# A change to a kernel

A Trainium2 kernel in raw Bass. Each change is traced through the code before it is run; then its result is given, and at the end why.

## The inputs

From the reference program:

~~~python
kernel_name = 'mk_decoder_postln_d2_seqx_r8_3a3897'
~~~

The reference program's inputs, by name, type and shape:

~~~text
x: float32 [32, 128, 128]
ctx_1024: float32 [32, 77, 128]
mask_Bx1x1xS2_if1: int32 [32, 1, 1, 77]
L0_attn_w_q: float32 [16, 64, 128]
L0_attn_w_k: float32 [16, 64, 128]
L0_attn_w_v: float32 [16, 64, 128]
L0_attn_w_o: float32 [128, 1024]
L0_xattn_Wq: float32 [128, 128]
L0_xattn_bq: float32 [128]
L0_xattn_Wk: float32 [128, 128]
L0_xattn_bk: float32 [128]
L0_xattn_Wv: float32 [128, 128]
L0_xattn_bv: float32 [128]
L0_xattn_Wo: float32 [128, 128]
L0_xattn_bo: float32 [128]
L0_xattn_w1: float32 [64, 3]
L0_xattn_b1: float32 [64]
L0_xattn_w2: float32 [64, 64]
L0_xattn_b2: float32 [64]
L0_xattn_w3: float32 [1, 64]
L0_xattn_b3: float32 [1]
L0_ffn_router_w: float32 [8, 128]
L0_ffn_expert_weights: float32 [8, 128, 128]
L1_attn_in_proj_w: float32 [512, 128]
L1_attn_conv_w: float32 [256, 1, 4]
L1_attn_conv_b: float32 [256]
L1_attn_x_proj_w: float32 [96, 256]
L1_attn_dt_proj_w: float32 [256, 64]
L1_attn_dt_proj_b: float32 [256]
L1_attn_A_log: float32 [256, 16]
L1_attn_D: float32 [256]
L1_attn_out_proj_w: float32 [128, 256]
L1_xattn_Wv: float32 [8, 8]
L1_xattn_Wk: float32 [8, 8]
L1_xattn_Wq: float32 [8, 8]
L1_xattn_Wo: float32 [128, 128]
L1_xattn_bo: float32 [128]
L1_ffn_gate_w: float32 [8, 128]
L1_ffn_w1: float32 [8, 128, 128]
L1_ffn_b1: float32 [8, 128]
L1_ffn_w2: float32 [8, 128, 128]
L1_ffn_b2: float32 [8, 128]
L1_ffn_w3: float32 [8, 128, 128]
L1_ffn_b3: float32 [8, 128]
L1_ffn_sw1: float32 [256, 128]
L1_ffn_sw2: float32 [256, 128]
L1_ffn_sw3: float32 [128, 256]
~~~

## The kernel

This version passes the check below. Parts that the changes do not touch are left out, as marked.

~~~python
from contextlib import ExitStack
import concourse.bass as bass
from concourse import mybir
F32 = mybir.dt.float32
BF16 = mybir.dt.bfloat16
I32 = mybir.dt.int32
ALU = mybir.AluOpType
ACT = mybir.ActivationFunctionType
X = mybir.AxisListType.X
P = 128
B = 32
G = 4
NG = B // G
W = G * P
SC = 77
EPS = 1e-5
AH, AD = 16, 64
XH, XD = 16, 8
E = 8
DI, NS, DR, KC = 256, 16, 64, 4
LOG_T_MIN, LOG_T_MAX = -2.302585092994046, 2.302585092994046
def stage_memory(nc, memory):
    return lambda name, shape, dtype=F32: memory.enter_context(nc.sbuf_tensor(name, shape, dtype))
class Core:
    pass
def ones_credit(engine, pairs):
    for semaphore, count in pairs:
        engine.sem_inc(semaphore, count)
def tail_dve_variance(c, dve, n):
    dve.wait_ge(c.xs_loaded, (n + 1) * 16)
    dve.tensor_tensor(c.resid[:, :, :], c.y_bank[:, :].rearrange("p (j d) -> p j d", j=G), c.xs[:, :, :],
                      ALU.add).then_inc(c.resid_done, 1)
    dve.drain()
    for j in range(G):
        dve.bn_stats(c.bn[:, j, :], c.resid[:, j, :])
    dve.drain()
    for j in range(G):
        dve.bn_aggr(c.meanvar[:, j, :], c.bn[:, j, :])
    dve.drain()
    dve.tensor_scalar(c.var_eps[:, :], c.meanvar[:, :, 1], EPS, None, ALU.add).then_inc(c.var_done, 1)
def tail_dve_norm(c, dve, n):
    dve.wait_ge(c.rstd_done, n + 1)
    dve.wait_ge(c.y_stored, (n + 1) * 16)
    if not c.last:
        dve.wait_ge(c.y_transposed, n + 1)
    for j in range(G):
        last = dve.tensor_scalar(c.ys[:, j, :], c.resid[:, j, :], c.meanvar[:, j, 0:1], c.rstd[:, j:j + 1],
                                 ALU.subtract, ALU.mult)
    last.then_inc(c.y_normed, 1)
def tail_dve(c, dve, n):
    tail_dve_variance(c, dve, n)
    tail_dve_norm(c, dve, n)
def tail_pool(c, pool, n):
    pool.wait_ge(c.var_done, n + 1)
    pool.tensor_tensor(c.rstd[:, :], c.var_eps[:, :], c.w["minus_half"][:, :], ALU.pow).then_inc(c.rstd_done, 1)
def tail_pe(c, pe, n, bank):
    if c.last:
        return
    pe.wait_ge(c.y_normed, n + 1)
    for j in range(G):
        last = pe.transpose(bank[:, j * P:(j + 1) * P], c.ys[:, j, :], c.w["ident"][:, :])
    last.then_inc(c.y_transposed, 1)
def tail_act(c, act, n, bank):
    if c.last:
        return
    act.wait_ge(c.y_transposed, n + 2)
    act.wait_ge(c.yT_stored, (n + 1) * 16)
    act.activation(c.yTs[:, :], bank[:, :], ACT.Copy).then_inc(c.yT_copied, 1)
def load_xT(c, sp, n, g, source_T, with_ctx=False):
# ... lines 70 to 90 left out
def sp_stage(c, sp):
    n0 = c.n0
    source, source_T, target, target_T = ends_of(c)
    load_xT(c, sp, n0, 0, source_T)
    load_xs(c, sp, n0, 0, source)
    with sp.Fori(0, NG - 1) as g:
        load_xT(c, sp, g + n0 + 1, g + 1, source_T)
        load_xs(c, sp, g + n0 + 1, g + 1, source)
        store_x(c, sp, g + n0, g, target, target_T)
    store_x(c, sp, n0 + NG - 1, NG - 1, target, target_T)
    all_stored(c, sp)
def sp_stage_ahead(c, sp, with_ctx):
    n0 = c.n0
    source, source_T, target, target_T = ends_of(c)
    load_xT(c, sp, n0, 0, source_T, with_ctx)
    load_xT(c, sp, n0 + 1, 1, source_T, with_ctx)
    load_xs(c, sp, n0, 0, source)
    with sp.Fori(0, NG - 2) as g:
        load_xT(c, sp, g + n0 + 2, g + 2, source_T, with_ctx)
        load_xs(c, sp, g + n0 + 1, g + 1, source)
        store_x(c, sp, g + n0, g, target, target_T)
    load_xs(c, sp, n0 + NG - 1, NG - 1, source)
    store_x(c, sp, n0 + NG - 2, NG - 2, target, target_T)
    store_x(c, sp, n0 + NG - 1, NG - 1, target, target_T)
    all_stored(c, sp)
def causal_attention(c, nc, stage):
    n0 = c.n0
    NQ = AH // 4
    CH = 6
    sem, bank = c.sem, c.bank
    memory = ExitStack()
    sb = stage_memory(nc, memory)
# ... lines 123 to 125 left out
    probs = sb("probs", [P, 4, 4, P])
# ... lines 127 to 143 left out
        def _(sp):
            sp_stage(c, sp)
        @block.gpsimd
        def _(pool):
            with pool.Fori(0, NG) as g:
                tail_pool(c, pool, g + n0)
            pool.wait_ge(c.late_loaded, c.late_count)
# ... lines 151 to 307 left out
def cross_attention(c, nc, stage):
    n0 = c.n0
    tempered = stage == 1
    w = {k[3:]: v for k, v in c.w.items() if k.startswith("x0_" if tempered else "x1_")}
    NC = 4
    HC = XH // NC
    QF = HC * XD
# ... lines 315 to 320 left out
    sem, bank = c.sem, c.bank
    memory = ExitStack()
    sb = stage_memory(nc, memory)
    pre = f"s{stage}_"
# ... lines 325 to 329 left out
    probs = sb(pre + "probs", [P, G, XH, SC])
# ... lines 331 to 340 left out
    scores_done, shift_done = sem(pre + "scores_done"), sem(pre + "shift_done")
    probs_done, pv_done = sem(pre + "probs_done"), sem(pre + "pv_done")
    normed, sum_inverted = sem(pre + "normed"), sem(pre + "sum_inverted")
    outT_copied, out_done = sem(pre + "outT_copied"), sem(pre + "out_done")
    zeros_set, mask_ready = sem(pre + "zeros_set"), sem(pre + "mask_ready")
    if tempered:
        SCALE = XD ** -0.5
# ... lines 348 to 359 left out
        inv_t_ready, scaled = sem(pre + "inv_t_ready"), sem(pre + "scaled")
        v_bias = w["bv"]
    else:
        SCALE = float(P) ** -0.5
# ... lines 364 to 376 left out
    def run(fori, ahead, middle):
        ahead(0, None, None, 0)
        middle(0, None, NA)
        ahead(1, 0, None, NA + NM)
        start, step = 2 * NA + NM, T + NM + NA
        with fori(0, NG - 2) as r:
            middle(r + 1, r, start + r * step)
            ahead(r + 2, r + 1, r, start + r * step + (T + NM))
        start = start + (NG - 2) * step
        middle(NG - 1, NG - 2, start)
        ahead(None, NG - 1, NG - 2, None)
        middle(None, NG - 1, start + T + NM)
        ahead(None, None, NG - 1, None)
    with nc.Block() as block:
        @block.sync
        def _(sp):
            if not tempered:
                sp.dma_start(mask_int[:, :], c.dram["mask"]).then_inc(mask_loaded, 16)
            sp_stage_ahead(c, sp, with_ctx=True)
# ... lines 396 to 410 left out
            def scale(b, j):
                if j == 0:
                    pool.wait_ge(inv_t_ready, b + 1)
                pool.wait_ge(pv_done, (b * G + (j + 1)) * NC)
                pool.tensor_tensor(probs[:, j, :, :], raw[:, j, :, :],
                                   inv_t[:, j, :].unsqueeze(2).broadcast_to([P, XH, SC]),
                                   ALU.mult).then_inc(scaled, 1)
# ... lines 418 to 453 left out
        def _(pe):
# ... lines 455 to 498 left out
            def temperature_layer(g, k, base, order):
# ... lines 500 to 506 left out
                else:
                    pe.wait_ge(ring_free, base + order.index(f"mlp{k - 1}") + 3)
                    rows, weight, source = ((64, w["w1"], feats), (P, w["w2"], hidden1), (P, w["w3"], hidden2))[k - 1]
# ... lines 510 to 561 left out
        def _(act):
            def first_exp(g, j):
                act.wait_ge(shift_done, g * G + (j + 2))
                act.wait_ge(sums_done, g * G + (j + 1))
                for power in (1, 2):
                    act.activation(exp1[:, j % 2, power - 1, :, :], raw[:, j, :, :], ACT.Exp,
                                   scale=power * SCALE).then_inc(exp1_done, 1)
# ... lines 569 to 576 left out
            def copy_queries(g, source, base):
                act.wait_ge(scores_done, g * G + 4)
                bias = w["bq"] if tempered else None
                for q in range(NC):
                    rows = slice(q * QF, (q + 1) * QF)
                    last = act.activation(q_quad[rows, q, :], source[rows, :], ACT.Identity,
                                          bias=bias[rows, 0:1] if tempered else 0.0)
# ... lines 584 to 613 left out
            def temperature_layer(g, k, base, order):
# ... lines 615 to 617 left out
                out, rows, func, bias = ((feats, 3, ACT.Identity, w["feat_bias"]), (hidden1, 64, ACT.Gelu, w["b1"]),
# ... lines 619 to 657 left out
        def _(dve):
# ... lines 659 to 686 left out
            def invert_sum(b, j):
                dve.wait_ge(probs_done, b * G + (j + 5))
                dve.tensor_reduce(row_sum[:, j, :], probs[:, j, :, :], X, ALU.add)
                dve.drain()
                dve.reciprocal(row_inv[:, j, :], row_sum[:, j, :]).then_inc(sum_inverted, 1)
            def ahead(g, b, tail, base):
                if tail is not None:
                    dve.wait_ge(out_done, tail * G + (G + 2))
# ... lines 695 to 715 left out
            if tempered:
                ones_credit(dve, [(sums_done, 2), (scaled, 4)])
            else:
                dve.wait_ge(mask_loaded, 16)
                dve.tensor_scalar(key_bias[:, :, :].rearrange("p b t -> p (b t)"), mask_int[:, :], 0, -1e20,
# ... lines 721 to 811 stand in the diff
                        for j in range(G):
                            last = pe.matmul(c.y_bank[:, j * P:(j + 1) * P], scaled[:, e % R, j * P:(j + 1) * P],
                                             c.w["e_experts"][:, e, :], start=False,
                                             stop=(e == E - 1 and j == G - 1))
# ... lines 816 to 861 stand in the diff
    sem, bank = c.sem, c.bank
    memory = ExitStack()
# ... lines 864 to 896 stand in the diff
                    rhs, w_h, w_gate = c.xTs[:, :], c.w["f_sw1"][:, s, :], c.w["f_sw2"][:, s, :]
                else:
                    e = s - NSH
                    rhs, w_h, w_gate = scaled[:, e % 2, :], c.w["f_w1"][:, e, :], c.w["f_w3"][:, e, :]
                    pe.wait_ge(scaled_done, g * E + (e + 1))
                pe.wait_ge(hidden_done, n + 1)
                pe.matmul(h_bank[s % 2][:, :], w_h, rhs, start=True, stop=True).then_inc(h_done, 1)
                pe.wait_ge(product_done, n + 1)
                pe.matmul(gate_bank[s % 2][:, :], w_gate, rhs, start=True, stop=True).then_inc(gate_done, 1)
            def outer(g, s):
                n = g * NI + s
# ... lines 908 to 949 stand in the diff
                    act.wait_ge(product_done, n + 1)
                    bias = c.w["f_b1"][:, s - NSH:s - NSH + 1] if s >= NSH else 0.0
                    act.activation(hidden[:, s % 2, :], h_bank[s % 2][:, :], ACT.Silu, bias=bias)\
                        .then_inc(hidden_done, 1)
                    if s >= NSH:
# ... lines 955 to 961 stand in the diff
                e = s - NSH
                dve.wait_ge(w_done, g * E + (e + 1))
                dve.wait_ge(gate_done, g * NI + (s + 1))
                dve.scalar_tensor_tensor(scaled[:, e % 2, :], w_bank[e % 2][:, :], 0.0, c.xTs[:, :],
                                         ALU.max, ALU.mult).then_inc(scaled_done, 1)
            def mask(g, s):
                e = s - NSH
                dve.wait_ge(gate_copied, g * E + (e + 1))
                dve.scalar_tensor_tensor(gate[:, s % 2, :], w_bank[e % 2][:, :], 0.0, gate[:, s % 2, :],
                                         ALU.is_ge, ALU.mult).then_inc(masked, 1)
            def multiply(g, s):
                n = g * NI + s
# ... lines 974 to 1005 stand in the diff
    sem, bank = c.sem, c.bank
    memory = ExitStack()
    sb = stage_memory(nc, memory)
    TD = DI // P
    U = NS * TD
    R, RD, RC = 4, 8, 4
    L = P + 1
    BC = 2 * NS
# ... lines 1014 to 1016 left out
    padded = sb("m_padded", [P, TD, G, P + KC - 1])
    conv, u = sb("m_conv", [P, TD, W]), sb("m_u", [P, TD, W])
    z, gate = sb("m_z", [P, TD, W]), sb("m_gate", [P, TD, W])
# ... lines 1020 to 1026 stand in the diff
    minus_a, diagonal = sb("m_minus_a", [P, TD, NS]), sb("m_diagonal", [P, TD, P])
    decay, drive = sb("m_decay", [P, RD, G * L]), sb("m_drive", [P, R, G * L])
    state = sb("m_state", [P, R, G * L])
    c_wide = sb("m_c_wide", [P, RC, W])
    read = sb("m_read", [P, R, W])
    y = sb("m_y", [P, TD, W])
    zeros_set, a_exp, setup_done = sem("m_zeros_set"), sem("m_a_exp"), sem("m_setup_done")
    ring_done, ring_free = sem("m_ring_done"), sem("m_ring_free")
    conv_done, gate_done, u_done = sem("m_conv_done"), sem("m_gate_done"), sem("m_u_done")
# ... lines 1036 to 1041 left out
    read_done, summed, y_ready = sem("m_read_done"), sem("m_summed"), sem("m_y_ready")
    out_done = sem("m_out_done")
    b_bank, c_bank = [bank(0), bank(1)], bank(2)
# ... lines 1045 to 1051 left out
    def run(fori, front, group, tail):
        front(0)
        group(0, 1, None)
        with fori(0, NG - 2) as r:
            group(r + 1, r + 2, r)
        group(NG - 1, None, NG - 2)
        tail(NG - 1)
    with nc.Block() as block:
        @block.sync
        def _(sp):
            sp_stage_ahead(c, sp, with_ctx=False)
        @block.gpsimd
        def _(pool):
# ... lines 1065 to 1068 left out
            def group(g, h, tail):
                for m in range(U):
                    n = m // TD
                    pool.wait_ge(scanned, g * U + (m + 1 + RD))
                    pool.wait_ge(c_copied, g * NS + (n + 2))
                    pool.wait_ge(summed, g * U + (m + 1))
                    pool.tensor_tensor(by_sequence(read[:, m % R, :]), unit(state, m % R),
                                       by_sequence(c_wide[:, n % RC, :]), ALU.mult).then_inc(read_done, 1)
                    if m == 5 and tail is not None:
                        tail_pool(c, pool, tail + n0)
                    if m == 28 and h is not None:
                        add_linear(h)
            for buffer in (padded, decay, drive, dt_in, parts):
                last = pool.memset(buffer[:], 0.0)
            last.then_inc(zeros_set, 1)
            run(pool.Fori, add_linear, group, lambda g: tail_pool(c, pool, g + n0))
        @block.tensor
        def _(pe):
            def entry(h, name, products):
                pe.wait_ge(ring_free, number(h, name) + 1)
                out = ring_bank[ENTRIES.index(name) % 2]
                for i, (rows, weights, operand) in enumerate(products):
                    last = pe.matmul(out[0:rows, :], weights, operand, start=(i == 0), stop=(i == len(products) - 1))
                    if name == "dt" and i == 0:
                        last.then_inc(c.xTs_used, 1)
                last.then_inc(ring_done, 1)
            def front_step(h, n):
                if n == 0:
                    pe.wait_ge(c.xTs_loaded, (h + n0 + 1) * 16)
# ... lines 1098 to 1107 left out
                if n == 9:
                    pe.wait_ge(ring_free, number(h, "dt") + 3)
                for t in range(TD):
                    if n == 9 + t:
# ... lines 1112 to 1122 stand in the diff
                pe.wait_ge(c.resid_done, g + n0 + 1)
                if not c.last:
                    pe.wait_ge(c.yT_copied, g + n0 + 1)
                for j in range(G):
# ... lines 1127 to 1129 left out
                last.then_inc(out_done, 1)
# ... lines 1131 to 1133 left out
            def group(g, h, tail):
# ... lines 1135 to 1144 left out
                for n in range(NS):
# ... lines 1146 to 1149 left out
                    for t in range(TD):
                        m = n * TD + t
                        pe.wait_ge(read_done, g * U + (m + 1 + 2 * R))
                        pe.matmul(sum_bank[t][:, :], c.w["ident"][:, :], read[:, m % R, :],
                                  start=False, stop=(n == NS - 1)).then_inc(summed, 1)
# ... lines 1155 to 1160 left out
            def tail(g):
# ... lines 1162 to 1167 left out
        def _(act):
# ... lines 1169 to 1171 left out
            def front_step(h, n):
                if n == 3:
                    for t in range(TD):
                        src = taken(h, f"in{t}")
                        act.activation(conv[:, t, :], src[:, :], ACT.Identity, scale=c.w["m_conv"][:, t, KC - 1:KC],
                                       bias=c.w["m_conv_bias"][:, t:t + 1])
# ... lines 1178 to 1191 left out
                if n == 13:
                    for t in range(TD):
                        src = taken(h, f"delta{t}")
                        bias = c.w["m_dt_bias"][:, t:t + 1]
# ... lines 1196 to 1218 left out
            def group(g, h, tail):
                act.wait_ge(delta_done, g + 1)
                for n in range(NS):
                    for t in range(TD):
                        m = n * TD + t
                        act.wait_ge(scanned, g * U + (m + 1))
                        act.activation(unit(decay, m % RD), by_sequence(delta[:, t, :]), ACT.Exp,
                                       scale=minus_a[:, t, n:n + 1]).then_inc(decay_done, 1)
# ... lines 1227 to 1246 left out
        def _(dve):
            def tap(h, k, t):
# ... lines 1249 to 1253 left out
                weight = c.w["m_conv"][:, t, first:first + 1]
# ... lines 1255 to 1296 left out
            def gated_output(g):
                for t in range(TD):
                    dve.wait_ge(summed, g * U + (U - TD + t + 5))
                    if t == 0:
                        dve.wait_ge(gate_done, g + 2)
                        dve.wait_ge(out_done, g + 1)
                    dve.tensor_tensor(y[:, t, :], sum_bank[t][:, :], gate[:, t, :], ALU.mult).then_inc(y_ready, 1)
            def tail_step(g, m):
                if m == 0:
                    gated_output(g)
                if m == 5:
                    dve.wait_ge(out_done, g + 2)
# ... lines 1309 to 1316 left out
            def group(g, h, tail):
# ... lines 1318 to 1329 left out
                    make_du(h)
            def tail(g):
                for m in range(U):
                    tail_step(g, m)
# ... lines 1334 to 1355 stand in the diff
    "f_sw1": ([P, 2, P], F32), "f_sw2": ([P, 2, P], F32), "f_sw3": ([P, 2, P], F32),
    "ones_row": ([1, P], F32), "head_of": ([P, XH], F32),
    "own_head": ([P, 4], F32),
    "x0_wq": ([P, P], F32), "x0_wk": ([P, P], F32), "x0_wv": ([P, P], F32), "x0_wo": ([P, P], F32),
# ... lines 1360 to 1366 left out
def decoder(nc, dram, out, stages=(0, 1, 2, 3, 4, 5)):
# ... lines 1368 to 1372 left out
    c.sem = nc.alloc_semaphore
    c.sb = lambda name, shape, dtype=F32: nc.alloc_sbuf_tensor(name, shape, dtype)
    psum = nc.alloc_psum_tensor("psum", [P, 8, 512], F32)
    c.psum = psum
    c.bank = lambda i: psum[:, i, :]
    c.y_bank = c.bank(7)
# ... lines 1379 to 1384 stand in the diff
    c.xT_all = c.sb("xT_all", [P, B * P])
    c.xs = c.sb("xs", [P, G, P])
    c.xTs = c.sb("xTs", [P, W])
    c.ctxTs = c.sb("ctxTs", [P, G * SC])
# ... lines 1389 to 1398 left out
    c.resid_done = c.sem("resid_done")
    c.var_done, c.rstd_done = c.sem("var_done"), c.sem("rstd_done")
    c.y_normed, c.y_transposed = c.sem("y_normed"), c.sem("y_transposed")
    c.y_stored, c.yT_copied, c.yT_stored = c.sem("y_stored"), c.sem("yT_copied"), c.sem("yT_stored")
    c.xs_loaded, c.xTs_loaded, c.xTs_used = c.sem("xs_loaded"), c.sem("xTs_loaded"), c.sem("xTs_used")
    c.ctx_loaded = c.sem("ctx_loaded")
    with nc.Block() as block:
        @block.sync
        def _(sp):
            ones_credit(sp, [(c.resid_done, 1), (c.y_stored, 16), (c.yT_stored, 16), (c.y_transposed, 1),
                             (c.yT_copied, 1), (c.xTs_used, 1)])
            for name in KEPT + EARLY:
                sp.dma_start(c.w[name][:], dram[name]).then_inc(c.early_loaded, 16)
            sp.wait_ge(c.early_loaded, 16 * len(KEPT + EARLY))
        @block.gpsimd
        def _(pool):
            pool.memset(c.zeros16[:, :], 0.0)
            for name in late:
                pool.dma_start(c.w[name][:], dram[name]).then_inc(c.late_loaded, 16)
            if stages[0] != 0:
                pool.wait_ge(c.late_loaded, c.late_count)
        @block.vector
# ... lines 1421 to 1426 stand in the diff
        c.last = stage == stages[-1]
        c.n0 = stages.index(stage) * NG
        c.ctx0 = sum(x in (1, 4) for x in stages[:stages.index(stage)]) * NG
# ... lines 1430 to 1449 left out
def layouts(a):
    import numpy as np
    f32 = np.float32
    token = np.arange(P)
    d = {
# ... lines 1455 to 1462 left out
        "a_wo": a["L0_attn_w_o"].T.reshape(8, P, P).transpose(1, 0, 2),
        "earlier": np.broadcast_to(np.arange(E)[None, :] < np.arange(E)[:, None], (P, E, E)).astype(f32),
        "e_router": a["L0_ffn_router_w"].T, "e_experts": a["L0_ffn_expert_weights"].transpose(1, 0, 2),
# ... lines 1466 to 1472 stand in the diff
        "f_router": a["L1_ffn_gate_w"].T, "f_w1": a["L1_ffn_w1"].transpose(2, 0, 1),
        "f_w2": a["L1_ffn_w2"].transpose(2, 0, 1), "f_w3": a["L1_ffn_w3"].transpose(2, 0, 1),
        "f_b1": a["L1_ffn_b1"].T, "f_b2": a["L1_ffn_b2"].T, "f_b3": a["L1_ffn_b3"].T,
# ... lines 1476 to 1509 left out
~~~

## The check

Each version is built for the chip and then run in the instruction-level simulator with its race detector on. The run must end, and the outputs must be finite and agree with the reference within bounds. A version can fail by a data race, a semaphore race, a deadlock, NaN or inf, wrong values, a read of memory that it has not written, or a refusal by the build. The simulator fills memory that was never written with NaN and refuses most reads of bytes that still belong to an earlier tile.

## Change 1, to the kernel above

~~~diff
--- before.py
+++ after.py
@@ -721,91 +721,137 @@
                                   ALU.is_equal, ALU.mult).then_inc(mask_ready, 1)
             run(dve.Fori, ahead, middle)
     memory.close()
-class Router:
-    def __init__(self, c, sb, sem, pre, weight):
-        self.c, self.weight = c, weight
-        self.shifted, self.probs = sb(pre + "r_shifted", [P, G, E]), sb(pre + "r_probs", [P, G, E])
-        self.rank, self.chosen = sb(pre + "r_rank", [P, G, E]), sb(pre + "r_chosen", [P, G, E])
-        self.w = sb(pre + "r_w", [P, G, E])
-        self.best, self.total, self.inverse = (sb(pre + "r_" + x, [P, G]) for x in ("best", "total", "inverse"))
-        self.above, self.equal = sb(pre + "r_above", [P, G, E, E]), sb(pre + "r_equal", [P, G, E, E])
-        self.logits_done, self.shift_done = sem(pre + "logits_done"), sem(pre + "r_shift_done")
-        self.exp_done, self.routed = sem(pre + "r_exp_done"), sem(pre + "routed")
-    def pe(self, pe, g, bank):
-        for j in range(G):
-            last = pe.matmul(bank[:, j * E:(j + 1) * E], self.c.xTs[:, j * P:(j + 1) * P], self.weight[:, :],
-                             start=True, stop=True)
-        last.then_inc(self.logits_done, 1)
-    def act(self, act, g):
-        act.wait_ge(self.shift_done, g + 1)
-        act.activation(self.probs[:, :, :], self.shifted[:, :, :], ACT.Exp).then_inc(self.exp_done, 1)
-    def dve(self, dve, g, bank):
-        dve.wait_ge(self.logits_done, g + 1)
-        logits = bank[:, 0:G * E].rearrange("p (j e) -> p j e", j=G)
-        wide = [P, G, E]
-        dve.tensor_reduce(self.best[:, :], logits, X, ALU.max)
-        dve.drain()
-        dve.tensor_tensor(self.shifted[:, :, :], logits, self.best[:, :].unsqueeze(2).broadcast_to(wide),
-                          ALU.subtract).then_inc(self.shift_done, 1)
-        dve.wait_ge(self.exp_done, g + 1)
-        dve.tensor_reduce(self.total[:, :], self.probs[:, :, :], X, ALU.add)
-        dve.drain()
-        dve.reciprocal(self.inverse[:, :], self.total[:, :])
-        dve.drain()
-        dve.tensor_tensor(self.probs[:, :, :], self.probs[:, :, :],
-                          self.inverse[:, :].unsqueeze(2).broadcast_to(wide), ALU.mult)
-        dve.drain()
-        other = self.probs[:, :, :].unsqueeze(2).broadcast_to([P, G, E, E])
-        own = self.probs[:, :, :].unsqueeze(3).broadcast_to([P, G, E, E])
-        dve.tensor_tensor(self.above[:, :, :, :], other, own, ALU.is_gt)
-        dve.tensor_tensor(self.equal[:, :, :, :], other, own, ALU.is_equal)
-        dve.drain()
-        dve.tensor_tensor(self.equal[:, :, :, :], self.equal[:, :, :, :],
-                          self.c.w["earlier"][:, :, :].unsqueeze(1).broadcast_to([P, G, E, E]), ALU.mult)
-        dve.drain()
-        dve.tensor_tensor(self.above[:, :, :, :], self.above[:, :, :, :], self.equal[:, :, :, :], ALU.add)
-        dve.drain()
-        dve.tensor_reduce(self.rank[:, :, :], self.above[:, :, :, :], X, ALU.add)
-        dve.drain()
-        dve.tensor_scalar(self.chosen[:, :, :], self.rank[:, :, :], 1.5, None, ALU.is_lt)
-        dve.drain()
-def broadcast_weight(c, pe, out, router, e):
-    for j in range(G):
-        last = pe.matmul(out[:, j * P:(j + 1) * P], router.w[:, j, e:e + 1].broadcast_to([P, P]),
-                         c.w["ident"][:, :], start=True, stop=True)
-    return last
+def route(c, nc, pre, weight, wT, finish):
+    memory = ExitStack()
+    sb = stage_memory(nc, memory)
+    sem = lambda name: c.sem(pre + name)
+    wide, square = [P, B, E], [P, B, E, E]
+    shifted, probs, chosen = sb(pre + "shifted", wide), sb(pre + "probs", wide), sb(pre + "chosen", wide)
+    best, total, inverse = (sb(pre + name, [P, B]) for name in ("best", "total", "inverse"))
+    above, equal, rank = sb(pre + "above", square), sb(pre + "equal", square), sb(pre + "rank", wide)
+    w, rest = sb(pre + "w", wide), sb(pre + "rest", wide)
+    parts = sb(pre + "parts", [P, B, P], BF16)
+    logits_done, shift_done, exp_done = sem("logits_done"), sem("shift_done"), sem("exp_done")
+    zeros_set, split, turned, copied = sem("zeros_set"), sem("split"), sem("turned"), sem("copied")
+    logits = c.bank(0)[:, 0:B * E].rearrange("p (b e) -> p b e", b=B)
+    with nc.Block() as block:
+        @block.gpsimd
+        def _(pool):
+            pool.memset(parts[:], 0.0).then_inc(zeros_set, 1)
+        @block.tensor
+        def _(pe):
+            for b in range(B):
+                last = pe.matmul(c.bank(0)[:, b * E:(b + 1) * E], c.xT_all[:, b * P:(b + 1) * P], weight[:, :],
+                                 start=True, stop=True)
+            last.then_inc(logits_done, 1)
+            pe.wait_ge(split, 1)
+            for g in range(NG):
+                if g >= 2:
+                    pe.wait_ge(copied, g - 1)
+                for j in range(G):
+                    last = pe.matmul(c.bank(1 + g % 2)[:, j * P:(j + 1) * P], parts[:, g * G + j, :],
+                                     c.ident16[:, :], start=True, stop=True)
+                last.then_inc(turned, 1)
+        @block.scalar
+        def _(act):
+            act.wait_ge(shift_done, 1)
+            act.activation(probs[:, :, :], shifted[:, :, :], ACT.Exp).then_inc(exp_done, 1)
+            for g in range(NG):
+                act.wait_ge(turned, g + 1)
+                act.activation(wT[:, g * W:(g + 1) * W], c.bank(1 + g % 2)[:, :], ACT.Copy).then_inc(copied, 1)
+        @block.vector
+        def _(dve):
+            dve.wait_ge(logits_done, 1)
+            dve.tensor_reduce(best[:, :], logits, X, ALU.max)
+            dve.drain()
+            dve.tensor_tensor(shifted[:, :, :], logits, best[:, :].unsqueeze(2).broadcast_to(wide),
+                              ALU.subtract).then_inc(shift_done, 1)
+            dve.wait_ge(exp_done, 1)
+            dve.tensor_reduce(total[:, :], probs[:, :, :], X, ALU.add)
+            dve.drain()
+            dve.reciprocal(inverse[:, :], total[:, :])
+            dve.drain()
+            dve.tensor_tensor(probs[:, :, :], probs[:, :, :], inverse[:, :].unsqueeze(2).broadcast_to(wide), ALU.mult)
+            dve.drain()
+            other = probs[:, :, :].unsqueeze(2).broadcast_to(square)
+            own = probs[:, :, :].unsqueeze(3).broadcast_to(square)
+            dve.tensor_tensor(above[:], other, own, ALU.is_gt)
+            dve.tensor_tensor(equal[:], other, own, ALU.is_equal)
+            dve.drain()
+            dve.tensor_tensor(equal[:], equal[:], c.w["earlier"][:, :, :].unsqueeze(1).broadcast_to(square), ALU.mult)
+            dve.drain()
+            dve.tensor_tensor(above[:], above[:], equal[:], ALU.add)
+            dve.drain()
+            dve.tensor_reduce(rank[:, :, :], above[:], X, ALU.add)
+            dve.drain()
+            dve.tensor_scalar(chosen[:, :, :], rank[:, :, :], 1.5, None, ALU.is_lt)
+            dve.drain()
+            dve.tensor_tensor(w[:, :, :], probs[:, :, :], chosen[:, :, :], ALU.mult)
+            dve.drain()
+            finish(dve, probs, chosen, w, total, inverse, shifted)
+            high, mid, low = (parts[:, :, i * 32:i * 32 + E] for i in range(3))
+            dve.wait_ge(zeros_set, 1)
+            dve.tensor_copy(high, w[:, :, :])
+            dve.drain()
+            dve.tensor_tensor(rest[:, :, :], w[:, :, :], high, ALU.subtract)
+            dve.drain()
+            dve.tensor_copy(mid, rest[:, :, :])
+            dve.drain()
+            dve.tensor_tensor(low, rest[:, :, :], mid, ALU.subtract).then_inc(split, 1)
+    memory.close()
+def broadcast_weight(c, pe, out, wT, g, e):
+    return pe.matmul(out[:, :], c.part_rows[:, e:e + 1].broadcast_to([P, P]), wT[:, bass.ds(g * W, W)],
+                     start=True, stop=True)
 def linear_experts(c, nc, stage):
     n0 = c.n0
     sem, bank = c.sem, c.bank
     memory = ExitStack()
     sb = stage_memory(nc, memory)
     R = 4
-    router = Router(c, sb, sem, "e_", c.w["e_router"])
+    wT = sb("e_wT", [P, B * P], BF16)
+    bias = sb("e_bias", [P, B])
     scaled = sb("e_scaled", [P, R, W])
-    top_sum = sb("e_top_sum", [P, G])
-    probs_w, bias = sb("e_probs_w", [P, G, E]), sb("e_bias", [P, G])
     w_done, scaled_done, used = sem("e_w_done"), sem("e_scaled_done"), sem("e_used")
+    bias_added = sem("e_bias_added")
     w_bank = [bank(1), bank(2)]
+    def finish(dve, probs, chosen, w, top_sum, inverse, scratch):
+        dve.tensor_reduce(top_sum[:, :], w[:, :, :], X, ALU.add)
+        dve.drain()
+        dve.tensor_scalar(top_sum[:, :], top_sum[:, :], 1e-6, None, ALU.add)
+        dve.drain()
+        dve.reciprocal(inverse[:, :], top_sum[:, :])
+        dve.drain()
+        dve.tensor_tensor(w[:, :, :], w[:, :, :], inverse[:, :].unsqueeze(2).broadcast_to([P, B, E]), ALU.mult)
+        dve.drain()
+        dve.tensor_tensor(scratch[:, :, :], probs[:, :, :], w[:, :, :], ALU.mult)
+        dve.drain()
+        dve.tensor_reduce(bias[:, :], scratch[:, :, :], X, ALU.add)
+    route(c, nc, "e_r_", c.w["e_router"], wT, finish)
+    def run(fori, group, after):
+        group(0, None)
+        with fori(0, NG - 1) as r:
+            group(r + 1, r)
+        after(NG - 1)
     with nc.Block() as block:
         @block.sync
         def _(sp):
-            sp_stage(c, sp)
+            sp_stage_ahead(c, sp, with_ctx=False)
         @block.gpsimd
         def _(pool):
-            with pool.Fori(0, NG) as g:
-                tail_pool(c, pool, g + n0)
+            def group(g, tail):
+                if tail is not None:
+                    tail_pool(c, pool, tail + n0)
+            run(pool.Fori, group, lambda g: tail_pool(c, pool, g + n0))
         @block.tensor
         def _(pe):
-            with pe.Fori(0, NG) as g:
-                pe.wait_ge(c.xTs_loaded, (g + n0 + 1) * 16)
-                router.pe(pe, g, bank(0))
-                pe.wait_ge(c.resid_done, g + n0 + 1)
-                pe.matmul(c.y_bank[:, :], c.ident16[:, :], c.zeros16[:, :], start=True, stop=False)
-                pe.wait_ge(router.routed, g + 1)
+            def group(g, tail):
                 for s in range(E + 2):
                     if s < E:
                         pe.wait_ge(scaled_done, g * E + (s + 1))
-                        broadcast_weight(c, pe, w_bank[s % 2], router, s).then_inc(w_done, 1)
+                        broadcast_weight(c, pe, w_bank[s % 2], wT, g, s).then_inc(w_done, 1)
+                    if s == 2:
+                        pe.wait_ge(c.resid_done, g + n0 + 1)
+                        pe.matmul(c.y_bank[:, :], c.ident16[:, :], c.zeros16[:, :], start=True, stop=False)
                     if s >= 2:
                         e = s - 2
                         pe.wait_ge(scaled_done, g * E + (e + 3))
@@ -816,46 +862,53 @@
                             if e == E - 1 and j == 0:
                                 last.then_inc(c.xTs_used, 1)
                         last.then_inc(used, 1)
+                    if s == 7 and tail is not None:
+                        turn(tail)
+            def turn(g):
+                if not c.last:
+                    pe.wait_ge(c.yT_copied, g + n0 + 1)
                 tail_pe(c, pe, g + n0, bank(3))
+            run(pe.Fori, group, turn)
         @block.scalar
         def _(act):
-            with act.Fori(0, NG) as g:
-                router.act(act, g)
-                tail_act(c, act, g + n0, bank(3))
+            def group(g, tail):
+                if tail is not None:
+                    tail_act(c, act, tail + n0, bank(3))
+            run(act.Fori, group, lambda g: tail_act(c, act, g + n0, bank(3)))
         @block.vector
         def _(dve):
+            def scale(g, e):
+                dve.wait_ge(w_done, g * E + (e + 1))
+                dve.wait_ge(used, g * E + (e + 1))
+                if e == 0:
+                    dve.wait_ge(c.xTs_loaded, (g + n0 + 1) * 16)
+                dve.tensor_tensor(scaled[:, e % R, :], w_bank[e % 2][:, :], c.xTs[:, :], ALU.mult)\
+                    .then_inc(scaled_done, 1)
+            def add_bias(g):
+                dve.wait_ge(c.xs_loaded, (g + n0 + 1) * 16)
+                dve.tensor_tensor(c.xs[:, :, :], c.xs[:, :, :],
+                                  bias[:, bass.ds(g * G, G)].unsqueeze(2).broadcast_to([P, G, P]), ALU.add)\
+                    .then_inc(bias_added, 1)
+            def variance(g):
+                dve.wait_ge(used, g * E + (E + R))
+                dve.wait_ge(bias_added, g + 1)
+                tail_dve_variance(c, dve, g + n0)
+            def group(g, tail):
+                scale(g, 0)
+                scale(g, 1)
+                if tail is not None:
+                    variance(tail)
+                for e in range(2, E):
+                    scale(g, e)
+                    if e == 4 and tail is not None:
+                        tail_dve_norm(c, dve, tail + n0)
+                    if e == 6:
+                        add_bias(g)
+            def after(g):
+                variance(g)
+                tail_dve_norm(c, dve, g + n0)
             ones_credit(dve, [(scaled_done, 2), (used, R)])
-            with dve.Fori(0, NG) as g:
-                wide = [P, G, E]
-                router.dve(dve, g, bank(0))
-                dve.tensor_tensor(router.w[:, :, :], router.probs[:, :, :], router.chosen[:, :, :], ALU.mult)
-                dve.drain()
-                dve.tensor_reduce(top_sum[:, :], router.w[:, :, :], X, ALU.add)
-                dve.drain()
-                dve.tensor_scalar(top_sum[:, :], top_sum[:, :], 1e-6, None, ALU.add)
-                dve.drain()
-                dve.reciprocal(router.inverse[:, :], top_sum[:, :])
-                dve.drain()
-                dve.tensor_tensor(router.w[:, :, :], router.w[:, :, :],
-                                  router.inverse[:, :].unsqueeze(2).broadcast_to(wide), ALU.mult)\
-                    .then_inc(router.routed, 1)
-                dve.drain()
-                dve.tensor_tensor(probs_w[:, :, :], router.probs[:, :, :], router.w[:, :, :], ALU.mult)
-                for e in range(E):
-                    dve.wait_ge(w_done, g * E + (e + 1))
-                    dve.wait_ge(used, g * E + (e + 1))
-                    if e == 0:
-                        dve.wait_ge(c.xTs_loaded, (g + n0 + 1) * 16)
-                    dve.tensor_tensor(scaled[:, e % R, :], w_bank[e % 2][:, :], c.xTs[:, :], ALU.mult)\
-                        .then_inc(scaled_done, 1)
-                dve.tensor_reduce(bias[:, :], probs_w[:, :, :], X, ALU.add)
-                dve.drain()
-                dve.wait_ge(c.xs_loaded, (g + n0 + 1) * 16)
-                for j in range(G):
-                    dve.tensor_scalar(c.xs[:, j, :], c.xs[:, j, :], bias[:, j:j + 1], None, ALU.add)
-                dve.drain()
-                dve.wait_ge(used, g * E + (E + R))
-                tail_dve(c, dve, g + n0)
+            run(dve.Fori, group, after)
     memory.close()
 def gated_experts(c, nc, stage):
     n0 = c.n0
@@ -864,33 +917,58 @@
     sb = stage_memory(nc, memory)
     NSH = 2
     NI = NSH + E
-    router = Router(c, sb, sem, "f_", c.w["f_router"])
+    wT = sb("f_wT", [P, B * P], BF16)
     scaled = sb("f_scaled", [P, 2, W])
     hidden = sb("f_hidden", [P, 2, W])
     gate = sb("f_gate", [P, 2, W])
     product = sb("f_product", [P, 2, W])
+    expert_sum = sb("f_expert_sum", [P, 2, W])
+    no_sum = sb("f_no_sum", [P, W])
     w_done, scaled_done = sem("f_w_done"), sem("f_scaled_done")
     h_done, gate_done, hidden_done = sem("f_h_done"), sem("f_gate_done"), sem("f_hidden_done")
     gate_copied, masked, out_done = sem("f_gate_copied"), sem("f_masked"), sem("f_out_done")
-    product_done, summed = sem("f_product_done"), sem("f_summed")
-    router_bank, out_bank = bank(0), bank(5)
+    product_done, shared_summed, added, y_done = sem("f_product_done"), sem("f_shared_summed"), sem("f_added"), sem("f_y_done")
+    out_bank = bank(5)
     w_bank, h_bank, gate_bank = [bank(1), bank(2)], [bank(3), bank(6)], [bank(4), bank(0)]
+    def finish(dve, probs, chosen, w, total, inverse, scratch):
+        dve.scalar_tensor_tensor(w[:, :, :], chosen[:, :, :], -1.0, w[:, :, :], ALU.add, ALU.add)
+        dve.drain()
+    route(c, nc, "f_r_", c.w["f_router"], wT, finish)
+    def run(fori, group, after):
+        group(0, None)
+        with fori(0, NG - 1) as r:
+            group(r + 1, r)
+        after(NG - 1)
     with nc.Block() as block:
         @block.sync
         def _(sp):
-            sp_stage(c, sp)
+            sp_stage_ahead(c, sp, with_ctx=False)
         @block.gpsimd
         def _(pool):
-            with pool.Fori(0, NG) as g:
-                tail_pool(c, pool, g + n0)
+            def add(g, e):
+                pool.wait_ge(product_done, g * NI + (NSH + e + 3))
+                if e == 0:
+                    pool.wait_ge(y_done, g + 1)
+                    former = no_sum[:, :]
+                else:
+                    pool.wait_ge(added, g * E + (e + 2))
+                    former = expert_sum[:, (e - 1) % 2, :]
+                pool.tensor_tensor(expert_sum[:, e % 2, :], former, product[:, (NSH + e) % 2, :], ALU.add)\
+                    .then_inc(added, 1)
+            def group(g, tail):
+                for e in range(E):
+                    add(g, e)
+                    if e == 0 and tail is not None:
+                        tail_pool(c, pool, tail + n0)
+            pool.memset(no_sum[:, :], 0.0)
+            pool.drain()
+            run(pool.Fori, group, lambda g: tail_pool(c, pool, g + n0))
         @block.tensor
         def _(pe):
             def weight(g, s):
                 e = s - NSH
-                if e == 0:
-                    pe.wait_ge(router.routed, g + 1)
                 pe.wait_ge(masked, g * E + (e + 1))
-                broadcast_weight(c, pe, w_bank[e % 2], router, e).then_inc(w_done, 1)
+                broadcast_weight(c, pe, w_bank[e % 2], wT, g, e).then_inc(w_done, 1)
             def inner(g, s):
                 n = g * NI + s
                 if s < NSH:
@@ -908,42 +986,42 @@
                 pe.wait_ge(hidden_done, n + 3)
                 pe.wait_ge(product_done, n + 2)
                 pe.matmul(out_bank[:, :], c.w["f_w2"][:, s - NSH, :], hidden[:, s % 2, :],
-                          start=True, stop=True).then_inc(out_done, 1)
-            def accumulate(g, s):
-                n = g * NI + s
-                pe.wait_ge(product_done, n + 3)
+                                 start=True, stop=True).then_inc(out_done, 1)
+            def accumulate_shared(g, s):
+                pe.wait_ge(product_done, g * NI + (s + 3))
                 if s == 0:
                     pe.wait_ge(c.resid_done, g + n0 + 1)
                     pe.matmul(c.y_bank[:, :], c.ident16[:, :], c.zeros16[:, :], start=True, stop=False)
-                rhs = c.w["f_sw3"][:, s, :] if s < NSH else c.w["ident"][:, :]
                 for j in range(G):
-                    last = pe.matmul(c.y_bank[:, j * P:(j + 1) * P], product[:, s % 2, j * P:(j + 1) * P], rhs,
-                                     start=False, stop=(s == NI - 1 and j == G - 1))
-                    if s == NI - 2 and j == 0:
-                        last.then_inc(c.xTs_used, 1)
-                last.then_inc(summed, 1)
-            with pe.Fori(0, NG) as g:
+                    last = pe.matmul(c.y_bank[:, j * P:(j + 1) * P], product[:, s % 2, j * P:(j + 1) * P],
+                                     c.w["f_sw3"][:, s, :], start=False, stop=False)
+                last.then_inc(shared_summed, 1)
+            def accumulate_experts(g):
+                pe.wait_ge(added, g * E + (E + 2))
+                for j in range(G):
+                    last = pe.matmul(c.y_bank[:, j * P:(j + 1) * P],
+                                     expert_sum[:, (E - 1) % 2, j * P:(j + 1) * P], c.w["ident"][:, :],
+                                     start=False, stop=(j == G - 1))
+                last.then_inc(y_done, 1)
+            def group(g, tail):
                 pe.wait_ge(c.xTs_loaded, (g + n0 + 1) * 16)
-                pe.wait_ge(product_done, g * NI + 2)
-                router.pe(pe, g, router_bank)
-                for s in range(NI + 2):
+                for s in range(NI + 1):
                     if s < NI:
-                        if s == 1:
-                            pe.wait_ge(router.shift_done, g + 1)
                         inner(g, s)
+                    if s == 0 and tail is not None:
+                        accumulate_experts(tail)
                     if NSH <= s + 1 < NI:
                         weight(g, s + 1)
                     if NSH <= s - 1 < NI:
                         outer(g, s - 1)
-                    if s >= 2:
-                        accumulate(g, s - 2)
-                if not c.last:
-                    tail_pe(c, pe, g + n0, out_bank)
+                    if 2 <= s < NSH + 2:
+                        accumulate_shared(g, s - 2)
+                    if s == NI - 1:
+                        pe.sem_inc(c.xTs_used, 1)
+            run(pe.Fori, group, accumulate_experts)
         @block.scalar
         def _(act):
-            ones_credit(act, [(hidden_done, 2)])
-            with act.Fori(0, NG) as g:
-                router.act(act, g)
+            def group(g, tail):
                 for s in range(NI):
                     n = g * NI + s
                     act.wait_ge(h_done, n + 1)
@@ -955,7 +1033,9 @@
                         act.wait_ge(gate_done, n + 3)
                         act.activation(gate[:, s % 2, :], gate_bank[s % 2][:, :], ACT.Identity,
                                        bias=c.w["f_b3"][:, s - NSH:s - NSH + 1]).then_inc(gate_copied, 1)
-                tail_act(c, act, g + n0, out_bank)
+            ones_credit(act, [(hidden_done, 2)])
+            act.preload_act_table(ACT.Silu)
+            run(act.Fori, group, lambda g: None)
         @block.vector
         def _(dve):
             def scale(g, s):
@@ -974,32 +1054,39 @@
                 if s < NSH:
                     dve.wait_ge(hidden_done, n + 3)
                     dve.wait_ge(gate_done, n + 3)
-                    dve.wait_ge(summed, n + 1)
+                    dve.wait_ge(added, g * E + (s + 1))
                     dve.tensor_tensor(product[:, s % 2, :], gate_bank[s % 2][:, :], hidden[:, s % 2, :],
                                       ALU.mult).then_inc(product_done, 1)
                     return
                 e = s - NSH
                 dve.wait_ge(masked, g * E + (e + 3))
                 dve.wait_ge(out_done, g * E + (e + 1))
-                dve.wait_ge(summed, n + 1)
+                if e < 2:
+                    dve.wait_ge(shared_summed, g * NSH + (e + 1))
+                else:
+                    dve.wait_ge(added, g * E + (e + 1))
                 dve.scalar_tensor_tensor(product[:, s % 2, :], out_bank[:, :], c.w["f_b2"][:, e:e + 1],
                                          gate[:, s % 2, :], ALU.add, ALU.mult).then_inc(product_done, 1)
-            ones_credit(dve, [(gate_done, 2), (masked, 2), (product_done, 2), (summed, 2)])
-            with dve.Fori(0, NG) as g:
-                router.dve(dve, g, router_bank)
-                dve.tensor_tensor(router.w[:, :, :], router.probs[:, :, :], router.chosen[:, :, :], ALU.mult)
-                dve.drain()
-                dve.scalar_tensor_tensor(router.w[:, :, :], router.chosen[:, :, :], -1.0, router.w[:, :, :],
-                                         ALU.add, ALU.add).then_inc(router.routed, 1)
+            def variance(g):
+                dve.wait_ge(y_done, g + 2)
+                tail_dve_variance(c, dve, g + n0)
+            def group(g, tail):
                 for s in range(NI + 1):
                     if s > NSH:
                         mask(g, s - 1)
                     if NSH <= s + 1 < NI:
                         scale(g, s + 1)
+                    if s == 1 and tail is not None:
+                        variance(tail)
                     if s >= 1:
                         multiply(g, s - 1)
-                dve.wait_ge(summed, g * NI + (NI + 2))
-                tail_dve(c, dve, g + n0)
+                    if s == 4 and tail is not None:
+                        tail_dve_norm(c, dve, tail + n0)
+            def after(g):
+                variance(g)
+                tail_dve_norm(c, dve, g + n0)
+            ones_credit(dve, [(gate_done, 2), (masked, 2), (product_done, 2), (added, 2), (y_done, 1)])
+            run(dve.Fori, group, after)
     memory.close()
 def mamba(c, nc, stage):
     n0 = c.n0
@@ -1020,7 +1107,7 @@
     dt_in = sb("m_dt_in", [P, W])
     bc, rest, rest2 = sb("m_bc", [3 * BC, W]), sb("m_rest", [3 * BC, W]), sb("m_rest2", [3 * BC, W])
     high, mid = sb("m_high", [3 * BC, W], BF16), sb("m_mid", [3 * BC, W], BF16)
-    parts, part_rows = sb("m_parts", [P, W], BF16), sb("m_part_rows", [P, BC], BF16)
+    parts = sb("m_parts", [P, W], BF16)
     exp_v, one_plus, lost = sb("m_exp_v", [P, TD, W]), sb("m_one_plus", [P, TD, W]), sb("m_lost", [P, TD, W])
     positive, log_part = sb("m_positive", [P, TD, W]), sb("m_log", [P, TD, W])
     delta, du = sb("m_delta", [P, TD, W]), sb("m_du", [P, TD, W])
@@ -1112,11 +1199,11 @@
                         entry(h, f"delta{t}", [(P, c.w["m_dt"][:, t * P:(t + 1) * P], dt_in[:, :])])
             def broadcast_b(g, n):
                 pe.wait_ge(drive_done, (g * NS + n + 1) * 2)
-                pe.matmul(b_bank[n % 2][:, :], part_rows[:, n:n + 1].broadcast_to([P, P]), parts[:, :],
+                pe.matmul(b_bank[n % 2][:, :], c.part_rows[:, n:n + 1].broadcast_to([P, P]), parts[:, :],
                           start=True, stop=True).then_inc(b_done, 1)
             def broadcast_c(g, n):
                 pe.wait_ge(c_copied, g * NS + (n + 1))
-                pe.matmul(c_bank[:, :], part_rows[:, NS + n:NS + n + 1].broadcast_to([P, P]), parts[:, :],
+                pe.matmul(c_bank[:, :], c.part_rows[:, NS + n:NS + n + 1].broadcast_to([P, P]), parts[:, :],
                           start=True, stop=True).then_inc(c_done, 1)
             def project_out(g):
                 pe.wait_ge(y_ready, g * TD + 4)
@@ -1334,22 +1421,22 @@
             dve.wait_ge(a_exp, 1)
             dve.tensor_scalar(minus_a[:, :, :], minus_a[:, :, :], -1.0, None, ALU.mult)
             for t in range(TD):
-                dve.tensor_scalar(diagonal[:, t, :], c.w["ident"][:, :], c.w["m_d"][:, t:t + 1], None, ALU.mult)
-            dve.tensor_copy(part_rows[:, :], c.w["m_part_rows"][:, :]).then_inc(setup_done, 1)
+                last = dve.tensor_scalar(diagonal[:, t, :], c.w["ident"][:, :], c.w["m_d"][:, t:t + 1], None, ALU.mult)
+            last.then_inc(setup_done, 1)
             dve.wait_ge(zeros_set, 1)
             ones_credit(dve, [(drive_done, 4), (scanned, RD), (read_done, 2 * R), (summed, 4), (y_ready, 2), (out_done, 1),
                               (decay_done, 1), (c_done, 1)])
             run(dve.Fori, front, group, tail)
     memory.close()
-KEPT = ["ident", "minus_half"]
+KEPT = ["ident", "part_rows", "minus_half"]
 EARLY = ["causal", "a_wq", "a_wk", "a_wv", "a_wo"]
 WEIGHTS = {
-    "ident": ([P, P], F32), "causal": ([P, P], F32), "minus_half": ([P, G], F32),
+    "ident": ([P, P], F32), "part_rows": ([P, 2 * NS], F32), "causal": ([P, P], F32), "minus_half": ([P, G], F32),
     "a_wq": ([P, AH * AD], F32), "a_wk": ([P, AH * AD], F32), "a_wv": ([P, AH * AD], F32),
     "a_wo": ([P, 8, P], F32),
     "earlier": ([P, E, E], F32), "e_router": ([P, E], F32), "e_experts": ([P, E, P], F32),
     "m_in": ([P, 2 * DI], F32), "m_conv": ([P, 2, KC], F32), "m_conv_bias": ([P, 2], F32),
-    "m_x_proj": ([P, 2, DR + 6 * NS], F32), "m_part_rows": ([P, 2 * NS], F32), "m_dt": ([P, DI], F32), "m_dt_bias": ([P, 2], F32),
+    "m_x_proj": ([P, 2, DR + 6 * NS], F32), "m_dt": ([P, DI], F32), "m_dt_bias": ([P, 2], F32),
     "m_a_log": ([P, 2, NS], F32), "m_d": ([P, 2], F32), "m_out": ([P, 2, P], F32),
     "f_router": ([P, E], F32), "f_w1": ([P, E, P], F32), "f_w2": ([P, E, P], F32), "f_w3": ([P, E, P], F32),
     "f_b1": ([P, E], F32), "f_b2": ([P, E], F32), "f_b3": ([P, E], F32),
@@ -1379,6 +1466,7 @@
     early_memory = ExitStack()
     late = [name for name in WEIGHTS if name not in EARLY + KEPT]
     c.w = {name: c.sb("w_" + name, *WEIGHTS[name]) for name in KEPT + late}
+    c.part_rows = c.sb("part_rows16", [P, 2 * NS], BF16)
     c.ident16, c.zeros16, c.causal16 = (c.sb(name, [P, n], BF16) for name, n in
                                         (("ident16", P), ("zeros16", W), ("causal16", W)))
     c.x_all = c.sb("x_all", [P, B, P])
@@ -1421,6 +1509,7 @@
         def _(dve):
             dve.wait_ge(c.early_loaded, 16 * len(KEPT + EARLY))
             dve.tensor_copy(c.ident16[:, :], c.w["ident"][:, :])
+            dve.tensor_copy(c.part_rows[:, :], c.w["part_rows"][:, :])
             dve.tensor_copy(c.causal16[:, :].rearrange("p (m t) -> p m t", m=G),
                             c.w["causal"][:, :].unsqueeze(1).broadcast_to([P, G, P]))
     for stage in stages:
@@ -1466,7 +1555,7 @@
         "m_in": a["L1_attn_in_proj_w"].T, "m_conv": by_block(a["L1_attn_conv_w"][:, 0, :]),
         "m_conv_bias": by_block(a["L1_attn_conv_b"]),
         "m_x_proj": by_block(np.concatenate([a["L1_attn_x_proj_w"].T] + [a["L1_attn_x_proj_w"][DR:].T] * 2, 1)),
-        "m_part_rows": ((token[:, None] % (2 * NS) == np.arange(2 * NS)[None, :]) & (token[:, None] < 6 * NS)).astype(f32),
+        "part_rows": ((token[:, None] % (2 * NS) == np.arange(2 * NS)[None, :]) & (token[:, None] < 6 * NS)).astype(f32),
         "m_dt": np.concatenate([a["L1_attn_dt_proj_w"].T, np.zeros((P - DR, DI), f32)]),
         "m_dt_bias": by_block(a["L1_attn_dt_proj_b"]), "m_a_log": by_block(a["L1_attn_A_log"]),
         "m_d": by_block(a["L1_attn_D"]), "m_out": by_block(a["L1_attn_out_proj_w"].T),
~~~

### Trace

**Step 1. Hunks, in diff order.**
- `Router` becomes `route(...)`, a block that routes all 32 sequences. It uses bank 0 for logits, banks 1 and 2 for turned weights, `parts`, `wT`, and seven semaphores per call. `broadcast_weight` becomes one bf16 matmul against `c.part_rows`.
- `linear_experts`: SP changes from `sp_stage` to `sp_stage_ahead`. The tail of g runs inside group g+1. `add_bias` and `bias_added` are new, and `bias` is [P, 32].
- `gated_experts`: also `sp_stage_ahead`. Pool sums experts into `expert_sum`. `added`, `shared_summed` and `y_done` replace `summed`. `xTs_used` comes from a `sem_inc`.
- `mamba`: `part_rows` becomes `c.part_rows`, and `setup_done` moves to the last `diagonal` write.
- Decoder, tables, layouts: `m_part_rows` becomes `part_rows` in KEPT, and the bf16 copy is made at setup.

**Step 2. Are route's values and shapes right?** Logits: 32 matmuls of 8 columns fill 256 fp32 = 1 KiB of bank 0. Each is a single group with `start=True`, so clearing the bank's bits spoils nothing. `parts` is bf16 [P, 32, 128], with high at 0..7, mid at 32..39 and low at 64..71. Product `parts[:, b, :]` against `ident16` puts column k on partition k. `part_rows` column e has ones at rows e, 32+e and 64+e, so the broadcast matmul sums the three pieces. The unwritten columns were zeroed by Pool, and `dve.wait_ge(zeros_set, 1)` precedes the copies. The values hold.

**Step 3. Route's ordering.** PE g=0 writes bank 1, g=1 bank 2, g=2 waits `copied >= 1`, g=7 waits `copied >= 6`, which is the copy of g=5, also in bank 2. Each bank is emptied before reuse. `split` rides on the `low` write, and drains stand behind `high` and `mid`. `scratch` is `shifted`, whose ACT reader ended before `exp_done`. In the linear `finish` the last reduce writes `bias`, read only in the next block. `c.xT_all` as a source rests on `ends_of`, whose lines are left out.

**Step 4. Linear experts, PE and DVE counters.** Credits are `scaled_done` 2 and `used` 4. PE s=0 waits `scaled_done >= 1`, which the credit meets, and s=1 waits 2, likewise. DVE `scale(0, 0)` waits `w_done >= 1` and `used >= 1`, so it proceeds. PE s=2 waits `scaled_done >= 3`, i.e. scale 0. For e=7 (s=9) PE executes `pe.wait_ge(scaled_done, g * E + (e + 3))`: for g=0 that is 10, so all eight real scales are required. Only after it does the matmul carry `last.then_inc(c.xTs_used, 1)`.

**Step 5. Does SP now deliver `xs` in time for `add_bias`?** Only the SP order has changed under the load functions. The new order is
`load_xT(c, sp, n0, 0, ...)`, `load_xT(c, sp, n0 + 1, 1, ...)`, `load_xs(c, sp, n0, 0, source)`.
`c.xTs` is one [P, W] buffer, with no slot index. The body of `load_xT` is left out. The printed protocol is a credit `(c.xTs_used, 1)` plus one increment per group, so the load of n must stand behind `xTs_used >= n + 1`; otherwise it would overwrite a buffer still being read. With n = n0+1, this needs group 0's increment.

The other side, DVE group 0, goes as follows:
- `scale(0, 0)` to `scale(0, 6)`, giving `scaled_done` 2 + 7 = 9.
- After e=6: `if e == 6: add_bias(g)`, whose first line is `dve.wait_ge(c.xs_loaded, (g + n0 + 1) * 16)`.
- `scale(0, 7)` comes only after that.

For group 0, `xs_loaded` must reach (n0+1)*16, which is the load of n0. SP issues this load behind the load of xT n0+1, which waits for group 0's `xTs_used`. PE gives that only at `scaled_done >= 10`, and the count stands at 9. The tenth increment is `scale(0, 7)`, behind the DVE wait.

**Step 6. Can anything break the ring?** Could an earlier increment stand in? `xTs_used` has the setup credit and one increment per finished group. In the linear stage it has exactly one site, e == E-1. `xs_loaded` comes from the `load_xs` calls, one per group, and earlier stages supplied only n0 of them. `scaled_done` is incremented by `scale` and the credit of 2. Could SP pass its own wait? SP is one in-order stream, so a DMA behind an unmet wait is never issued. Under the former `sp_stage`, `load_xT(n0)` and `load_xs(n0)` were adjacent and no such ring existed. The ring is closed: SP -> PE -> DVE -> SP. It does not depend on timing.

**Step 7. Is the same order harmless in the loop and elsewhere?** A middle trip, SP g=3: `load_xT` 5, then `load_xs` 4. DVE group 4's `add_bias` would need the latter behind group 4's own use, so it is the same ring. In gated experts `variance(tail)` for group g runs in group g+1, after group g's `xTs_used`, so `xs` for g is available there.

**Step 8. Gated experts, remaining places.** `added` carries credit 2. Pool's e=0 waits `product_done >= 5`, i.e. 2 + 3 products, and e=1 waits `added >= 3`. DVE's e=2 product waits `added >= g*8 + 3`, meaning sum 0 has read that slot. Shared slot s waits `added >= g*8 + s + 1`; for g=1, s=0 that is 9, credit 2 plus seven sums, so e=6's read of slot 0 is over. `y_done` credit 1 guards the overwrite of `expert_sum`. `pe.sem_inc(c.xTs_used, 1)` stands after `inner(9)` waited for scale 7, and the shared products had finished before the `product_done` waits. Pool operands are all SBUF, so no PSUM rule is touched.

**Step 9. Mamba and setup.** `c.part_rows` is written in the vector setup block after `early_loaded`, and `part_rows` is in KEPT, so it is loaded by then. The moved `setup_done` still follows `minus_a` on the same queue. Its readers are in lines left out.

**Step 10. Weighing.** The space growth is moderate, about 30 KiB of route scratch that closes before the main block, and mamba's buffers are larger. The numerics and PSUM use of route hold. The decisive finding is the ring of steps 5 and 6 in the first group of stage 2, certain on every schedule if `load_xT` waits for `xTs_used` as its credit implies. The forecast is a run that stops with SP, PE and DVE waiting on one another.

Verdict before the run: it deadlocks (chance of passing: 6 in 100).

### Result

The version deadlocked.

~~~text
DeadlockException: Deadlock detected!
simulate(): machine quiescent with 23 timeline(s) still parked — deadlock:
  Core 0: SP waits for PE, PE waits for DVE, DVE waits for SP.
  The program has branches, so an instruction said to be still to come may never run.
  Core 0: SP is stuck at I-3429 (DMACopy, kernel.py:71): xTs_used (Sem112) is 17 and must be >= 18. PE I-3568 (Matmult, kernel.py:859) would add 1, but PE is stuck at it; 9 more instructions would add to it.
  Core 0: PE is stuck at I-3568 (Matmult, kernel.py:859): e_scaled_done (Sem147) is 9 and must be >= 10. DVE I-3734 (TensorTensor, kernel.py:885) would add 1, but comes 2 instructions after I-3731, where DVE is stuck; 8 more instructions would add to it.
  Core 0: DVE is stuck at I-3731 (TensorTensor, kernel.py:889): xs_loaded (Sem110) is 256 and must be >= 272. SP I-3431 (DMACopy, 
~~~

## Trying a fix

Steps 5 and 6 found this ring: SP lacks `xTs_used` 18 (it is 17), PE lacks `e_scaled_done` 10 (it is 9), DVE lacks `xs_loaded` 272 (it is 256) in `add_bias`. The cut last line ends at SP's I-3431. `add_bias` has to follow the last `scale`.

~~~diff
--- before.py
+++ after.py
@@ -903,5 +903,5 @@
                     if e == 4 and tail is not None:
                         tail_dve_norm(c, dve, tail + n0)
-                    if e == 6:
+                    if e == 7:
                         add_bias(g)
             def after(g):
~~~

With `add_bias` behind `scale(g, 7)`, the tenth `e_scaled_done` arrives first, PE gives `xTs_used`, and SP reaches `load_xs` for the same group. `variance(tail)` still comes later in DVE order and still waits for `bias_added`. No count or space total changes. In the gated stage `xs` is first read one group later, so the slip is absent there. The remaining risk is a fault in code that this run never reached, mainly the gated stage's counts. Chance of passing: 87 in 100.

The patched version passed the check.

The run confirms that placing `add_bias` after the last `scale` opens the ring and that no later stage fails the check; the patched version was not run on a chip. The patch cures the fault and keeps `sp_stage_ahead`. It moves DVE's wait for `xs` from in front of `scale(g, 7)` to behind it, still in front of the next group's `scale`. `add_bias(tail)` just before `variance(tail)` would be another place by the code, not run.

## Why change 1 failed

The rule that decides the case: nothing behind an unmet wait on an in-order stream issues. It comes from the code and the message. Before the change, `sp_stage` issued a group's xs load ahead of the next xT load, and the bias came after all eight scales. A chip would hang too: the Trainium skill's page "Debugging Trainium Hangs" names unsatisfiable semaphore waits as a cause.

The trace in hindsight. The forecast was right. Steps 5 and 6 decided it and hold: step 5 has the ring and its counts, and step 6 closes it by finding no other increment.

Step 5 inferred the wait in `load_xT`, whose body is left out, from the credit. The message settles it for group 17. Step 7's middle trip was not reached by the failing run, since group 0 already stops. Step 3 on `ends_of` and step 9 on the readers of `setup_done` also rest on left-out lines. The failing run did not reach mamba. The patched version passed with those lines in place, which agrees with both steps but tests neither alone. The trace named no second fault, and the patched version showed none.

To carry over. When an instruction with a wait is moved ahead of another on one in-order queue, check that its wait can be met without any instruction that needs the one now behind it, and count the semaphores through the first group.
